# A change to a kernel

A Trainium2 kernel in raw Bass. Each change is traced through the code before it is run; then its result is given, and at the end why.

## The inputs

From the reference program:

~~~python
kernel_name = 'mk_gnn_ffn_d1_gnn_r8_fc1e0b'
~~~

The reference program's inputs, by name, type and shape:

~~~text
x: float32 [12500, 256]
src: int32 [200000]
dst: int32 [200000]
edge_weight: float32 [200000]
L0_gnn_c1_w1: float32 [256, 256]
L0_gnn_c1_b1: float32 [256]
L0_gnn_c1_w2: float32 [256, 256]
L0_gnn_c1_b2: float32 [256]
L0_gnn_c1_g: float32 [256]
L0_gnn_c1_b: float32 [256]
L0_gnn_bn1_g: float32 [256]
L0_gnn_bn1_b: float32 [256]
L0_gnn_c2_w1: float32 [256, 256]
L0_gnn_c2_b1: float32 [256]
L0_gnn_c2_w2: float32 [256, 256]
L0_gnn_c2_b2: float32 [256]
L0_gnn_c2_g: float32 [256]
L0_gnn_c2_b: float32 [256]
L0_gnn_bn2_g: float32 [256]
L0_gnn_bn2_b: float32 [256]
L0_ffn_Wr: float32 [256, 8]
L0_ffn_br: float32 [8]
L0_ffn_W1: float32 [8, 256, 256]
L0_ffn_b1: float32 [8, 256]
L0_ffn_g1: float32 [8, 256]
L0_ffn_be1: float32 [8, 256]
L0_ffn_m1: float32 [8, 256]
L0_ffn_v1: float32 [8, 256]
L0_ffn_W2: float32 [8, 256, 256]
L0_ffn_b2: float32 [8, 256]
L0_ffn_g2: float32 [8, 256]
L0_ffn_be2: float32 [8, 256]
L0_ffn_m2: float32 [8, 256]
L0_ffn_v2: float32 [8, 256]
L0_ffn_Wo: float32 [8, 256, 256]
L0_ffn_bo: float32 [8, 256]
~~~

## The kernel

This version passes the check below. Parts that the changes do not touch are left out, as marked.

~~~python
def build(nc, a, out):
    import math
    import concourse.bass as bass
    from concourse import mybir
    from contextlib import ExitStack
    fp32, f32r, i32 = mybir.dt.float32, mybir.dt.float32r, mybir.dt.int32
    ALU, ACT, AX = mybir.AluOpType, mybir.ActivationFunctionType, mybir.AxisListType
    P = 128
    N, C = a["x"].shape
    E = a["src"].shape[0]
    NX = a["L0_ffn_Wr"].shape[1]
    KC = C // P
    TPC = 4
    CH = TPC * P
    NCH = -(-N // CH)
    ET = -(-E // P)
    GT = 4
    GE = GT * P
    NG = -(-E // GE)
    GB = -(-NG // P)
    GW = GB * P
    TW = NG + NG % 2
    NB = -(-N // P)
# ... lines 24 to 29 left out
    USED = [[3, 2, 1, 0], [3, 2, 1, 0, 4]]
    RUNS = [(m, n, w, win) for w, runs in SHEETS for m, n, win in runs]
    SEGS, SHEET = [], []
    for i, (w, runs) in enumerate(SHEETS):
# ... lines 34 to 40 left out
    SHEET_S = [sum(count for count, w in SHEET[:i]) for i in range(len(SHEET) + 1)]
    FGL = [SEG_G[SHEET_S[len(used)]] for used in USED]
    FG = FGL[1]
    FB = -(-FG // P)
    FR = [min(P, FG - b * P) for b in range(FB)]
    seg_of = [k for k, (n, w, win) in enumerate(SEGS) for _ in range(n)]
    SLOPE, FLOOR = 5, 15
# ... lines 48 to 73 left out
    def sem(name):
        return top.enter_context(nc.semaphore(name))
# ... lines 76 to 97 left out
    ZERO_Q = [q + 5 for q in HOT_Q]
# ... lines 99 to 113 left out
    with top:
        ident = sb(top, "ident", [P, P])
# ... lines 116 to 118 left out
        ones_row = sb(top, "ones_row", [1, P])
# ... lines 120 to 150 left out
        src_col = sb(edges, "src_col", [P, GT * TW], i32)
        rel_col = sb(edges, "rel_col", [P, GT * TW])
        ew_col = sb(edges, "ew_col", [P, GT * TW])
        base_row = sb(edges, "base_row", [1, GW], i32)
        lane = sb(edges, "lane", [P, P])
        far = sb(edges, "far", [1, 1], i32)
        seg_i = sb(edges, "seg_i", [1, len(SEGS)], i32)
        key_col = sb(edges, "key_col", [P, GT * FG])
        low_col = sb(edges, "low_col", [P, GT * FG])
# ... lines 160 to 165 left out
        def first_layer():
            with ExitStack() as s:
# ... lines 168 to 171 left out
                raw = {"src": in_agg(0, i32), "dst": in_agg(1, i32), "ew": in_agg(2)}
                src_f, dst_f = in_agg(3), in_agg(4)
                col_row, rel_row, past_row, key_row, high_row, low_row = (
                    agg[:, 1, i * FB * GE:(i + 1) * FB * GE].rearrange("p (b e) -> p b e", e=GE) for i in range(6))
                high_i = agg[:, 1, 6 * FB * GE:7 * FB * GE].bitcast(i32).rearrange("p (b e) -> p b e", e=GE)
# ... lines 177 to 180 left out
                past_c = sb(s, "past_c", [P, FB])
# ... lines 182 to 185 left out
                seg_row = sb(s, "seg_row", [1, FB * P])
                last_row, win_row = sb(s, "last_row", [1, FB * P]), sb(s, "win_row", [1, FB * P])
                seg_c, shift_c = sb(s, "seg_c", [P, 3 * FB]), sb(s, "shift_c", [P, FB])
                tile_min, window_f = sb(s, "tile_min", [P, FB * GT]), sb(s, "window_f", [P, FB * GT])
                window_i = sb(s, "window_i", [P, FB * GT], i32)
                group_min = sb(s, "group_min", [P, GB])
                group_max = sb(s, "group_max", [P, GB])
                span = sb(s, "span", [P, 1])
                limit = sb(s, "limit", [P, GB])
                base_i = sb(s, "base_i", [GB, P], i32)
                prow = [sb(s, f"prow{i}", [P, P]) for i in range(3)]
                brow = sb(s, "brow", [1, 2 * C])
                X = [sb(s, f"a_x{i}", [P, TPC, C]) for i in range(3)]
# ... lines 199 to 202 left out
                pT = [ps(s, f"a_pt{i}", [P, KC * CH]) for i in range(2)]
# ... lines 204 to 206 left out
                cent_a, cent_v = sem("a_cent_a"), sem("a_cent_v")
                turned, evac = sem("a_turned"), sem("a_evac")
                init, clear = sem("init"), sem("clear")
# ... lines 210 to 233 stand in the diff
                bounds = [(ready[c] + 1, (c + 1) * CH) for c in range(FRONT_C[0], NCH - 1) if ready[c] + 1 < NG]
                least_of_groups = [(FGL[0], bounds[0][0], 0)] + [
                    (lo, hi, node) for (lo, node), (hi, _) in zip(bounds, bounds[1:] + [(NG, N)]) if hi > lo]
                full_blocks, last_groups, last_edges = NG // P, E // GE - (NG // P) * P, E % GE
                n_index = 1 + bool(last_groups) + bool(last_edges)
                with nc.Block() as block:
                    @block.sync
                    def _(g):
                        def load(c):
# ... lines 243 to 245 left out
                            for j, k, r, d in rows(a["x"], c):
                                g.dma_start(X[c % 3][0:r, j:j + k, :], d).then_inc(rows_in[c % 3], 16)
# ... lines 248 to 261 left out
                    def _(g):
                        g.memset(ident[:, :], 0.0).then_inc(init, 1)
                        g.wait_ge(init, 1)
                        g.affine_select(out=ident[:, :], in_=ident[:, :], compare_op=ALU.not_equal, fill=1.0, base=0,
                                        pattern=[[-1, P]], channel_multiplier=1).then_inc(init, 1)
                        g.memset(eps_ln[:, :], LN_EPS).then_inc(init, 1)
                        g.memset(eps_ffn[:, :], FFN_EPS).then_inc(init, 1)
                        g.memset(wr_raw[:, :, :], 0.0).then_inc(init, 1)
                        g.memset(br_col[:, :], 0.0).then_inc(init, 1)
                        g.memset(ones_row[:, :], 1.0).then_inc(init, 1)
                        g.iota(lane[:, :], pattern=[[1, P]], base=0, channel_multiplier=0,
                               allow_small_or_imprecise_dtypes=True).then_inc(init, 1)
                        g.memset(one_col[:, :], 1.0).then_inc(init, 1)
                        g.memset(zero_col[:, :], 0.0).then_inc(init, 1)
# ... lines 276 to 284 left out
                        ins.then_inc(init, 1)
# ... lines 286 to 292 left out
                        g.wait_ge(clear, 3)
                        for n, dram, landed in (("src", a["src"], src_in), ("dst", a["dst"], dst_in),
                                                ("ew", a["edge_weight"], ew_in)):
                            lo = full_blocks * P * GE
                            g.dma_start(raw[n][:, 0:full_blocks, :],
                                        dram[0:lo].rearrange("(b p e) -> p b e", p=P, e=GE)).then_inc(landed, 16)
                            if last_groups:
                                g.dma_start(raw[n][0:last_groups, GB - 1, :],
                                            dram[lo:lo + last_groups * GE].rearrange("(p e) -> p e", e=GE)).then_inc(landed, 16)
                            if last_edges:
                                lo += last_groups * GE
                                g.dma_start(raw[n][last_groups:last_groups + 1, GB - 1, 0:last_edges],
                                            dram[lo:E].rearrange("(p e) -> p e", p=1)).then_inc(landed, 16)
                                if n == "dst":
                                    need = GE - last_edges
                                    g.dma_start(raw[n][last_groups:last_groups + 1, GB - 1, last_edges:GE],
                                                dram[E - need:E].rearrange("(p e) -> p e", p=1)).then_inc(landed, 16)
                        g.wait_ge(init, 6)
                        g.dma_start(bo_sb[:, :], a["L0_ffn_bo"]).then_inc(par_in, 16)
                        g.dma_start(br_col[0:NX, :], a["L0_ffn_br"].rearrange("(p n) -> p n", n=1)).then_inc(par_in, 16)
                        g.dma_start(wr_raw[:, :, 0:NX], a["L0_ffn_Wr"].rearrange("(k p) n -> p k n", p=P)).then_inc(par_in, 16)
                        for i, n in enumerate(conv_names):
                            g.dma_start(prow[2][KC * i:KC * (i + 1), :],
                                        a[n].rearrange("(m p) -> m p", p=P)).then_inc(par_in, 16)
                        for layer in range(2):
                            for i, n in enumerate(("g", "b", "be", "m", "v")):
# ... lines 319 to 324 stand in the diff
                        g.dma_start(w1[:, :, :], conv_weight("w1", 0)).then_inc(w1_in, 16)
                        for l in range(2):
                            g.dma_start(brow[0:1, l * C:(l + 1) * C],
                                        a[f"L0_gnn_c{l + 1}_b1"].rearrange("(p n) -> p n", p=1)).then_inc(bias_in, 16)
                        g.wait_ge(init, 4)
                        for i in range(NCH + 4):
                            c = i - 2
                            if 0 <= c < NCH:
                                g.wait_ge(turned, c + 1)
                                if c >= 2:
                                    g.wait_ge(prod, c - 1)
                                nn = nodes(c)
# ... lines 337 to 342 stand in the diff
                                if c >= 2:
                                    g.wait_ge(turned, c - 1)
                                for j, r in tiles(c)[0:TPC - 1]:
                                    ins = g.activation(Y[c % 2][0:r, j, :], X[c % 3][0:r, j, :], ACT.Identity,
# ... lines 347 to 356 left out
                            if c < NCH:
                                g.wait_ge(aggr, c + 1)
                                for j, k, r in groups(c):
                                    v = mv_of(c)[0:r, j:j + k, 1]
# ... lines 361 to 367 stand in the diff
                                g.wait_ge(idx, SEG)
# ... lines 369 to 392 stand in the diff
                            g.memset(raw[n][:, GB - 1, :], 0).then_inc(clear, 1)
                        for i in range(NCH + 4):
                            c = i - 1
                            if 0 <= c < NCH:
                                if c >= 2:
                                    g.wait_ge(turned, c - 1)
                                if len(tiles(c)) == TPC:
                                    j, r = tiles(c)[TPC - 1]
                                    g.tensor_scalar(Y[c % 2][0:r, j, :], X[c % 3][0:r, j, :], mv_of(c)[0:r, j, 0:1], None,
                                                    ALU.subtract).then_inc(cent_v, 1)
# ... lines 403 to 408 left out
                            if 0 <= c < NCH:
# ... lines 410 to 415 left out
                                for j, r in tiles(c):
                                    ins = g.scalar_tensor_tensor(
                                        H[c % 3][0:r, j, :], pH[c % 2][0:r, j, :], mv_of(c)[0:r, j, 1:2], b1_all[0][0:r, :],
                                        ALU.mult, ALU.add)
                                ins.then_inc(biased, 1)
                            c = i
                            if c < NCH:
                                g.wait_ge(rows_in[c % 3], dma_value(c, 3))
                                for j, r in tiles(c):
                                    ins = g.bn_stats(ST[c % 2][0:r, j, :], X[c % 3][0:r, j, :])
# ... lines 426 to 431 left out
                                for j, k, r in groups(c):
                                    ins = g.tensor_scalar(mv_of(c)[0:r, j:j + k, 2], mv_of(c)[0:r, j:j + k, 0], -1.0, None, ALU.mult)
                                ins.then_inc(minus, 1)
                            if i == 1:
                                flat = pH[1][:, :, :].rearrange("p j n -> p (j n)")
                                g.wait_ge(side_p, BIASES)
                                for l in range(2):
# ... lines 439 to 468 stand in the diff
                                                    flat[0:1, SEG_G[k]:SEG_G[k + m]].rearrange("o (m n) -> o m n", n=n), AX.X, ALU.min)
                                if FG < FB * P:
                                    g.tensor_copy(seg_row[:, FG:FB * P], flat[0:1, FG:FB * P])
                                g.tensor_copy(base_f[:, :], flat[0:GB, 0:P]).then_inc(idx, 1)
                                g.wait_ge(idx, GMIN)
                                for (m, n, w, win), k in zip(RUNS, RUN_S):
                                    g.tensor_copy(seg_row[:, SEG_G[k]:SEG_G[k + m]].rearrange("o (m n) -> o m n", n=n),
                                                  seg_min[:, k:k + m].unsqueeze(2).broadcast_to([1, m, n]))
                                g.tensor_copy(base_i[:, :], base_f[:, :])
# ... lines 478 to 530 stand in the diff
                                for layer in range(2):
                                    ins = g.tensor_reduce(least[:, 1 + layer:2 + layer], seg_min[:, 0:SHEET_S[len(USED[layer])]], AX.X, ALU.max)
                                ins.then_inc(late, 1)
                                g.wait_ge(late, 2)
                                g.tensor_tensor(under_row, least_row, base_r, ALU.subtract)
                                g.tensor_tensor(over_row, base_r, most_row, ALU.subtract)
                                for layer in range(2):
                                    v = least[:, 1 + layer:2 + layer]
                                    ins = g.tensor_scalar(v, v, float(W_SEG - FRONT_C[layer] * CH), None, ALU.add)
                                ins.then_inc(late, 1)
                                g.wait_ge(late, 3)
                                g.tensor_reduce(least[:, 0:1], under_row, AX.X, ALU.max)
                                g.tensor_reduce(least[:, 3:4], over_row, AX.X, ALU.max).then_inc(late, 1)
                                g.wait_ge(late, 4)
                                g.tensor_reduce(least[:, 4:5], least[:, 0:4], AX.X, ALU.max).then_inc(late, 1)
# ... lines 546 to 561 stand in the diff
                                    ins = g.tensor_copy(dst[:, :], pT[(i - 1) % 2][:, k * P:k * P + w])
                                ins.then_inc(par_v, 1)
                        g.wait_ge(base_ld, 16)
                        g.wait_ge(window_st, 16 * FB)
                        g.memset(base_i[0:1, 0:1], 0)
                    @block.tensor
                    def _(g):
                        g.wait_ge(init, 2)
                        for i in range(NCH + 4):
                            c = i - 2
                            if 0 <= c < NCH:
# ... lines 573 to 575 left out
                                if c >= 2:
                                    g.wait_ge(evac, c - 1)
                                if c + 1 == I_REL:
                                    g.wait_ge(idx, GMIN)
# ... lines 580 to 586 stand in the diff
                                    g.wait_ge(par_v, 1)
                                for j, r in tiles(c):
                                    for k in range(KC):
# ... lines 590 to 595 stand in the diff
                                if c == 0:
                                    g.wait_ge(w1_in, 16)
                                if c == 1:
# ... lines 599 to 606 left out
                            if i == 1:
                                flat = pH[1][:, :, :].rearrange("p j n -> p (j n)")
                                g.wait_ge(init, 7)
                                g.wait_ge(bias_in, 32)
# ... lines 611 to 662 stand in the diff
        F0 = [f * GT for f in FGL]
        NTL = [ET - f for f in F0]
        NQL = [NG - f for f in FGL]
# ... lines 666 to 672 left out
        far_sem = {n: sem(f"far_{n}") for n in ("idx", "gathered", "landed", "onehot", "sums", "added", "fixed", "split",
                                                "whole", "turned", "kept", "stored")}
# ... lines 675 to 691 left out
        def hot(layer, t):
            f, j = HOT_G[layer][t // GT], t % GT
            n, w, win = SEGS[seg_of[f]]
# ... lines 695 to 753 left out
        for layer in range(2):
            at = []
            for k in ADD_SEQ[layer]:
                i, j = SEG_AT[k]
                last = unit_at[layer][NB * (USED[layer].index(i) + 1) - 1]
# ... lines 759 to 766 left out
        for layer in range(2):
# ... lines 768 to 770 left out
            at, last = [], ZERO_Q[layer] + 3 - gap
            for c in seq:
                last = max(free[c], last + gap if last + gap < n_q - 4 else last)
# ... lines 774 to 789 left out
        def aggregate(layer):
            with ExitStack() as s:
# ... lines 792 to 840 left out
                def turns(g, start=None, window=None, tile=None, after=None, chunk=None):
# ... lines 842 to 857 left out
                with nc.Block() as block:
                    @block.sync
                    def _(g):
                        if layer == 0:
                            g.wait_ge(window_st, 16 * FB)
# ... lines 863 to 866 left out
                        def load(a):
# ... lines 868 to 870 left out
                            if hg == 0 and i in MADE[layer]:
                                last = made.index(SHEET_S[i + 1] - 1)
# ... lines 873 to 894 left out
                    def _(g):
                        def gather(t):
# ... lines 897 to 900 left out
                            g.indirect_dma_start(G[t % R], None, h_dram[layer], bass.IndirectOffsetOnAxis(
                                ap=src_col[:, col:col + 1], axis=0)).then_inc(ga[t % R], 16)
# ... lines 903 to 907 left out
                        def tile(q, j):
                            g.tensor_copy(far_idx[:, :], src_col[:, bass.ds(q + j * TW, 1)]).then_inc(far_sem["idx"], 1)
# ... lines 910 to 921 left out
                    def _(g):
                        def hot_products(t):
                            f, j, m, w, win = hot(layer, t)
# ... lines 925 to 1006 left out
                    def _(g):
                        def clear(m, part=0, parts=1):
# ... lines 1009 to 1046 left out
                        if layer == 0:
                            for k in range(KC):
                                g.activation(agg[:, k, 0:UPPER[0]], zero_col[:, :].broadcast_to([P, UPPER[0]]), ACT.Copy).then_inc(agg_set, 1)
# ... lines 1050 to 1110 left out
                    def _(g):
# ... lines 1112 to 1121 left out
                        def hot_rows(t):
                            f, j, m, w, win = hot(layer, t)
# ... lines 1124 to 1130 left out
                        def hot_add(t):
                            f, j, m, w, win = hot(layer, t)
# ... lines 1133 to 1150 left out
                        def seg_add(n):
# ... lines 1152 to 1159 left out
                            win = agg[:, :, bass.ds(base, w)]
# ... lines 1161 to 1201 left out
                        for q in range(NQ):
# ... lines 1203 to 1209 left out
                            win = agg[:, :, bass.ds(base, wide)]
# ... lines 1211 to 1249 left out
                        def tile(q, j):
# ... lines 1251 to 1256 left out
                            win = agg[:, :, bass.ds(base, P)]
# ... lines 1258 to 1968 left out
        def sb_right(name, shape, dt=fp32):
            return top.enter_context(nc.sbuf_tensor(name, shape, dt, side="right"))
# ... lines 1971 to 1997 left out
~~~

## The check

Each version is built for the chip and then run in the instruction-level simulator with its race detector on. The run must end, and the outputs must be finite and agree with the reference within bounds. A version can fail by a data race, a semaphore race, a deadlock, NaN or inf, wrong values, a read of memory that it has not written, or a refusal by the build. The simulator fills memory that was never written with NaN and refuses most reads of bytes that still belong to an earlier tile.

## Change 1, to the kernel above

~~~diff
--- before.py
+++ after.py
@@ -210,24 +210,23 @@
                 w1_in, bias_in, par_in = sem("w1_in"), sem("bias_in"), sem("par_in")
                 src_in, dst_in, ew_in = sem("src_in"), sem("dst_in"), sem("ew_in")
                 spread_v = sem("spread_v")
-                idx = sem("idx")
+                idx, edge, spans = sem("idx"), sem("edge"), sem("spans")
                 side_p = sem("side_p")
-                BIASES, MINS, SEG_COLS, SPANS, TURNS = 1, 2, 3, 4, 4
+                BIASES, MINS, SEG_COLS, TURNS = 1, 2, 3, 3
                 turn_a, par_v = sem("turn_a"), sem("par_v")
                 base_st, base_ld = sem("base_st"), sem("base_ld")
                 late = sem("late")
-                SRC, DST, MIN, MAX, HIGH_I, HIGH, LOW = range(1, 8)
-                REL = LOW + GB
-                GMIN = REL + 2
-                (SEG, SEGC, SHIFT, COL, WINDOW, WINDOW_I, TILE_REL, PAST, KEY_IN, PAST_C, KEY, WIDE, FAR_MAX, WIDE_MAX,
-                 SPAN) = range(GMIN + 1, GMIN + 16)
-                SPAN_ALL, FAR = SPAN + 1, SPAN + 3
+                (SRC, DST, HIGH, LOW, REL, GMAX, SHIFT, COL, WINDOW, WINDOW_I, TILE_REL, PAST,
+                 KEY_IN, KEY, WIDE, FAR_MAX, WIDE_MAX) = range(1, 18)
+                MIN, TILE_MIN, MAX, HIGH_I, GMIN, SEG, SEGC, PAST_C = range(1, 9)
+                SPAN, SPAN_ALL, FAR = 1, 2, 4
                 per = (KC * CH) // GE
                 turns = [(what, list(range(lo, min(lo + per, GB))))
                          for lo in range(0, GB, per) for what in ("src", "ew", "dst")] + [("front", [b]) for b in range(FB)]
                 NT = len(turns)
-                I_INDEX, I_REL, I_SEG, I_BASE, I_TURN = 5, 6, 7, 8, 9
-                I_PAR = I_TURN + NT
+                I_INDEX, I_REL, I_SEG, I_TURN = 5, 6, 7, 8
+                I_BASE, I_PAR = I_TURN + NT, I_TURN + NT + 1
+                SPANS = TURNS + NT + 1
                 assert I_PAR < NCH
                 def mv_of(c):
                     return ln1[:, c * TPC:(c + 1) * TPC, :]
@@ -319,6 +318,56 @@
                                 w = NX * KC
                                 g.dma_start(prow[layer][w * i:w * (i + 1), :],
                                             a[f"L0_ffn_{n}{layer + 1}"].rearrange("e (m p) -> (e m) p", p=P)).then_inc(par_in, 16)
+                        low, last, win = (seg_c[:, n * FB:(n + 1) * FB] for n in range(3))
+                        by_tile = [v.rearrange("p b (j e) -> p (b j) e", e=P) for v in (rel_row, col_row)]
+                        g.wait_ge(src_in, 16 * n_index)
+                        g.tensor_copy(src_f[:, :, :], raw["src"][:, :, :]).then_inc(edge, 1)
+                        g.wait_ge(dst_in, 16 * (n_index + bool(last_edges)))
+                        g.tensor_copy(dst_f[:, :, :], raw["dst"][:, :, :]).then_inc(edge, 1)
+                        g.wait_ge(idx, HIGH_I)
+                        g.tensor_copy(high_row, high_i).then_inc(edge, 1)
+                        g.wait_ge(edge, HIGH)
+                        g.scalar_tensor_tensor(low_row, high_row, float(P), src_f[:, 0:FB, :], ALU.mult,
+                                               ALU.subtract).then_inc(edge, 1)
+                        g.wait_ge(idx, MAX)
+                        g.tensor_tensor(dst_f[:, :, :], dst_f[:, :, :], group_min[:, :].unsqueeze(2).broadcast_to([P, GB, GE]),
+                                        ALU.subtract).then_inc(edge, 1)
+                        g.tensor_tensor(group_max[:, :], group_max[:, :], group_min[:, :], ALU.subtract).then_inc(edge, 1)
+                        g.wait_ge(idx, SEGC)
+                        g.tensor_tensor(shift_c[:, :], group_min[:, 0:FB], low, ALU.subtract).then_inc(edge, 1)
+                        g.wait_ge(edge, SHIFT)
+                        g.tensor_tensor(col_row[:, :, :], dst_f[:, 0:FB, :], shift_c[:, :].unsqueeze(2).broadcast_to([P, FB, GE]),
+                                        ALU.add).then_inc(edge, 1)
+                        for b in range(FB):
+                            ins = g.tensor_scalar(window_f[:, b * GT:(b + 1) * GT], tile_min[:, b * GT:(b + 1) * GT],
+                                                  low[:, b:b + 1], last[:, b:b + 1], ALU.subtract, ALU.min)
+                        ins.then_inc(edge, 1)
+                        g.wait_ge(edge, WINDOW)
+                        g.tensor_copy(window_i[:, :], window_f[:, :]).then_inc(edge, 1)
+                        g.tensor_tensor(by_tile[0], by_tile[1], window_f[:, :].unsqueeze(2).broadcast_to([P, FB * GT, P]),
+                                        ALU.subtract).then_inc(edge, 1)
+                        g.wait_ge(edge, TILE_REL)
+                        for b in range(FB):
+                            ins = g.tensor_scalar(past_row[:, b, :], rel_row[:, b, :], win[:, b:b + 1], None, ALU.is_ge)
+                        ins.then_inc(edge, 1)
+                        for b in range(FB):
+                            ins = g.scalar_tensor_tensor(key_row[:, b, :], high_row[:, b, :], win[:, b:b + 1], rel_row[:, b, :],
+                                                         ALU.mult, ALU.add)
+                        ins.then_inc(edge, 1)
+                        g.wait_ge(edge, KEY_IN)
+                        g.scalar_tensor_tensor(key_row, past_row, -65536.0, key_row, ALU.mult, ALU.add).then_inc(edge, 1)
+                        g.wait_ge(edge, KEY)
+                        g.scalar_tensor_tensor(limit[:, :], group_max[:, :], float(SLOPE), limit[:, :], ALU.mult,
+                                               ALU.is_ge).then_inc(edge, 1)
+                        g.wait_ge(edge, WIDE)
+                        g.wait_ge(idx, PAST_C)
+                        for b, r in enumerate(FR):
+                            ins = g.scalar_tensor_tensor(group_max[0:r, b:b + 1], past_c[0:r, b:b + 1], float(P),
+                                                         group_max[0:r, b:b + 1], ALU.mult, ALU.max)
+                        ins.then_inc(edge, 1)
+                        g.wait_ge(edge, FAR_MAX)
+                        g.scalar_tensor_tensor(group_max[:, :], limit[:, :], float(P), group_max[:, :],
+                                               ALU.mult, ALU.max).then_inc(edge, 1)
                     N_PAR = 3 + len(conv_names) + 10
                     @block.scalar
                     def _(g):
@@ -337,6 +386,24 @@
                                 g.activation(YT[c % 2][:, :, 0:nn],
                                              pT[c % 2][:, :].rearrange("p (k n) -> p k n", k=KC)[:, :, 0:nn],
                                              ACT.Copy).then_inc(evac, 1)
+                            if I_TURN <= i < I_TURN + NT:
+                                what, bs = turns[i - I_TURN]
+                                dstbuf = {"src": src_col, "ew": ew_col, "dst": rel_col, "front": None}[what]
+                                g.wait_ge(side_p, TURNS + i - I_TURN + 1)
+                                if what == "front":
+                                    b, r = bs[0], FR[bs[0]]
+                                    for n, x in enumerate((key_col, low_col)):
+                                        ins = g.activation(
+                                            x[:, :].rearrange("p (j f) -> p j f", f=FG)[:, :, b * P:b * P + r],
+                                            pT[(i - 1) % 2][:, n * GE:(n + 1) * GE].rearrange("p (j f) -> p j f", f=P)[:, :, 0:r],
+                                            ACT.Copy)
+                                    bs = []
+                                for n, gb in enumerate(bs):
+                                    ins = g.activation(
+                                        dstbuf[:, :].rearrange("p (j q) -> p j q", q=TW)[:, :, gb * P:min((gb + 1) * P, TW)],
+                                        pT[(i - 1) % 2][:, n * GE:(n + 1) * GE].rearrange("p (j q) -> p j q", q=P)[
+                                            :, :, 0:min(P, TW - gb * P)], ACT.Copy)
+                                ins.then_inc(turn_a, 1)
                             c = i - 1
                             if 0 <= c < NCH:
                                 g.wait_ge(minus, c + 1)
@@ -361,7 +428,7 @@
                                     ins = g.activation(v, v, ACT.Sqrt, bias=eps_ln[0:r, :])
                                 ins.then_inc(sd, 1)
                             if i == I_BASE:
-                                g.wait_ge(idx, WINDOW_I)
+                                g.wait_ge(edge, WINDOW_I)
                                 for b, r in enumerate(FR):
                                     g.dma_start(window_dram[b * P:b * P + r, :], window_i[0:r, b * GT:(b + 1) * GT]).then_inc(window_st, 16)
                             if i == I_SEG:
@@ -369,24 +436,6 @@
                                 g.dma_start(base_dram, base_i[:, :]).then_inc(base_st, 16)
                                 g.wait_ge(base_st, 16)
                                 g.dma_start(base_row[:, :], base_dram.rearrange("(o b) p -> o (b p)", o=1)).then_inc(base_ld, 16)
-                            if I_TURN <= i < I_TURN + NT:
-                                what, bs = turns[i - I_TURN]
-                                dstbuf = {"src": src_col, "ew": ew_col, "dst": rel_col, "front": None}[what]
-                                g.wait_ge(side_p, TURNS + i - I_TURN + 1)
-                                if what == "front":
-                                    b, r = bs[0], FR[bs[0]]
-                                    for n, x in enumerate((key_col, low_col)):
-                                        ins = g.activation(
-                                            x[:, :].rearrange("p (j f) -> p j f", f=FG)[:, :, b * P:b * P + r],
-                                            pT[(i - 1) % 2][:, n * GE:(n + 1) * GE].rearrange("p (j f) -> p j f", f=P)[:, :, 0:r],
-                                            ACT.Copy)
-                                    bs = []
-                                for n, gb in enumerate(bs):
-                                    ins = g.activation(
-                                        dstbuf[:, :].rearrange("p (j q) -> p j q", q=TW)[:, :, gb * P:min((gb + 1) * P, TW)],
-                                        pT[(i - 1) % 2][:, n * GE:(n + 1) * GE].rearrange("p (j q) -> p j q", q=P)[
-                                            :, :, 0:min(P, TW - gb * P)], ACT.Copy)
-                                ins.then_inc(turn_a, 1)
                     @block.vector
                     def _(g):
                         for n in ("src", "dst", "ew"):
@@ -439,30 +488,21 @@
                                     ins = g.tensor_copy(b1_all[l][:, :], flat[:, l * C:(l + 1) * C])
                                 ins.then_inc(spread_v, 1)
                             if i == I_INDEX:
-                                g.wait_ge(clear, 3)
-                                g.wait_ge(src_in, 16 * n_index)
-                                g.tensor_copy(src_f[:, :, :], raw["src"][:, :, :]).then_inc(idx, 1)
-                                g.wait_ge(dst_in, 16 * (n_index + bool(last_edges)))
-                                g.tensor_copy(dst_f[:, :, :], raw["dst"][:, :, :]).then_inc(idx, 1)
-                                g.wait_ge(idx, DST)
+                                g.wait_ge(edge, DST)
                                 g.tensor_reduce(group_min[:, :], dst_f[:, :, :], AX.X, ALU.min).then_inc(idx, 1)
-                                g.tensor_reduce(group_max[:, :], dst_f[:, :, :], AX.X, ALU.max)
                                 g.tensor_reduce(tile_min[:, :], dst_f[:, 0:FB, :].rearrange("p b (j e) -> p (b j) e", e=P), AX.X,
                                                 ALU.min).then_inc(idx, 1)
+                                g.tensor_reduce(group_max[:, :], dst_f[:, :, :], AX.X, ALU.max).then_inc(idx, 1)
                                 g.tensor_single_scalar(high_i, raw["src"][:, 0:FB, :], P.bit_length() - 1,
                                                        ALU.arith_shift_right).then_inc(idx, 1)
-                                g.wait_ge(idx, HIGH_I)
-                                g.tensor_copy(high_row, high_i).then_inc(idx, 1)
-                                g.wait_ge(idx, HIGH)
-                                g.scalar_tensor_tensor(low_row, high_row, float(P), src_f[:, 0:FB, :], ALU.mult,
-                                                       ALU.subtract).then_inc(idx, 1)
+                            if i == I_TURN + NT // 2:
+                                g.wait_ge(edge, KEY_IN)
+                                g.tensor_reduce(past_c[:, :], past_row, AX.X, ALU.max).then_inc(idx, 1)
+                            if i == I_BASE - 1:
+                                g.wait_ge(edge, WIDE_MAX)
+                                g.tensor_reduce(span[:, :], group_max[:, :], AX.X, ALU.max).then_inc(spans, 1)
                             if i == I_REL:
                                 flat = pT[(i - 1) % 2]
-                                g.wait_ge(idx, MAX)
-                                for e in range(GB):
-                                    g.tensor_scalar(dst_f[:, e, :], dst_f[:, e, :], group_min[:, e:e + 1], None,
-                                                    ALU.subtract).then_inc(idx, 1)
-                                g.tensor_tensor(group_max[:, :], group_max[:, :], group_min[:, :], ALU.subtract).then_inc(idx, 1)
                                 g.wait_ge(side_p, MINS)
                                 for (m, n, w, win), k in zip(RUNS, RUN_S):
                                     g.tensor_reduce(seg_min[:, k:k + m],
@@ -478,53 +518,12 @@
                                 g.tensor_copy(seg_i[:, :], seg_min[:, :]).then_inc(idx, 1)
                             if i == I_SEG:
                                 flat = pT[(i - 1) % 2]
-                                low, last, win = (seg_c[:, n * FB:(n + 1) * FB] for n in range(3))
-                                by_tile = [v.rearrange("p b (j e) -> p (b j) e", e=P) for v in (rel_row, col_row)]
                                 g.wait_ge(side_p, SEG_COLS)
                                 g.tensor_copy(seg_c[:, :], flat[:, 0:3 * FB]).then_inc(idx, 1)
-                                g.wait_ge(idx, SEGC)
-                                g.tensor_tensor(shift_c[:, :], group_min[:, 0:FB], low, ALU.subtract).then_inc(idx, 1)
-                                g.wait_ge(idx, SHIFT)
-                                for b in range(FB):
-                                    ins = g.tensor_scalar(col_row[:, b, :], dst_f[:, b, :], shift_c[:, b:b + 1], None, ALU.add)
-                                ins.then_inc(idx, 1)
-                                for b in range(FB):
-                                    ins = g.tensor_scalar(window_f[:, b * GT:(b + 1) * GT], tile_min[:, b * GT:(b + 1) * GT],
-                                                          low[:, b:b + 1], last[:, b:b + 1], ALU.subtract, ALU.min)
-                                ins.then_inc(idx, 1)
-                                g.wait_ge(idx, WINDOW)
-                                g.tensor_copy(window_i[:, :], window_f[:, :]).then_inc(idx, 1)
-                                g.tensor_tensor(by_tile[0], by_tile[1], window_f[:, :].unsqueeze(2).broadcast_to([P, FB * GT, P]),
-                                                ALU.subtract).then_inc(idx, 1)
-                                g.wait_ge(idx, TILE_REL)
-                                for b in range(FB):
-                                    ins = g.tensor_scalar(past_row[:, b, :], rel_row[:, b, :], win[:, b:b + 1], None, ALU.is_ge)
-                                ins.then_inc(idx, 1)
-                                for b in range(FB):
-                                    ins = g.scalar_tensor_tensor(key_row[:, b, :], high_row[:, b, :], win[:, b:b + 1], rel_row[:, b, :],
-                                                                 ALU.mult, ALU.add)
-                                ins.then_inc(idx, 1)
-                                g.wait_ge(idx, KEY_IN)
-                                g.tensor_reduce(past_c[:, :], past_row, AX.X, ALU.max).then_inc(idx, 1)
-                                g.scalar_tensor_tensor(key_row, past_row, -65536.0, key_row, ALU.mult, ALU.add).then_inc(idx, 1)
-                                g.wait_ge(idx, KEY)
-                                g.wait_ge(init, 11)
-                                g.scalar_tensor_tensor(limit[:, :], group_max[:, :], float(SLOPE), limit[:, :], ALU.mult,
-                                                       ALU.is_ge).then_inc(idx, 1)
-                                g.wait_ge(idx, WIDE)
-                                for b, r in enumerate(FR):
-                                    ins = g.scalar_tensor_tensor(group_max[0:r, b:b + 1], past_c[0:r, b:b + 1], float(P),
-                                                                 group_max[0:r, b:b + 1], ALU.mult, ALU.max)
-                                ins.then_inc(idx, 1)
-                                g.wait_ge(idx, FAR_MAX)
-                                g.scalar_tensor_tensor(group_max[:, :], limit[:, :], float(P), group_max[:, :],
-                                                       ALU.mult, ALU.max).then_inc(idx, 1)
-                                g.wait_ge(idx, WIDE_MAX)
-                                g.tensor_reduce(span[:, :], group_max[:, :], AX.X, ALU.max).then_inc(idx, 1)
                             if i == I_BASE:
                                 flat = pT[(i - 1) % 2]
                                 g.wait_ge(side_p, SPANS)
-                                g.tensor_reduce(span[0:1, :], flat[0:1, 0:P], AX.X, ALU.max).then_inc(idx, 1)
+                                g.tensor_reduce(span[0:1, :], flat[0:1, 0:P], AX.X, ALU.max).then_inc(spans, 1)
                                 g.wait_ge(late, 1)
                                 g.wait_ge(base_ld, 16)
                                 g.tensor_copy(base_r, base_row[:, :])
@@ -546,16 +545,16 @@
                                 g.wait_ge(late, 5)
                                 g.tensor_scalar(least[:, 5:6], least[:, 4:5], 0.0, float(P), ALU.is_gt, ALU.mult).then_inc(late, 1)
                                 g.wait_ge(late, 6)
-                                g.wait_ge(idx, SPAN_ALL)
+                                g.wait_ge(spans, SPAN_ALL)
                                 g.tensor_tensor(span[0:1, :], span[0:1, :], least[:, 5:6], ALU.max).then_inc(late, 1)
                                 g.wait_ge(late, 7)
                                 g.tensor_scalar(least[:, 6:7], span[0:1, :], float(P), float(P), ALU.is_ge, ALU.mult).then_inc(late, 1)
                                 g.wait_ge(late, 8)
                                 g.tensor_tensor(span[0:1, :], span[0:1, :], least[:, 6:7], ALU.add).then_inc(late, 1)
                                 g.wait_ge(late, 9)
-                                g.tensor_copy(far[:, :], span[0:1, :]).then_inc(idx, 1)
-                                g.wait_ge(idx, SPAN_ALL + 1)
-                                g.tensor_single_scalar(far[:, :], far[:, :], P.bit_length() - 1, ALU.arith_shift_right).then_inc(idx, 1)
+                                g.tensor_copy(far[:, :], span[0:1, :]).then_inc(spans, 1)
+                                g.wait_ge(spans, SPAN_ALL + 1)
+                                g.tensor_single_scalar(far[:, :], far[:, :], P.bit_length() - 1, ALU.arith_shift_right).then_inc(spans, 1)
                             if i == I_PAR:
                                 g.wait_ge(side_p, TURNS + NT + 1)
                                 for k, (dst, w) in enumerate(((ffn_p[0], 5 * NX * KC), (ffn_p[1], 5 * NX * KC), (conv_p, 10 * KC))):
@@ -580,7 +579,7 @@
                                 if c + 1 == I_SEG:
                                     g.wait_ge(idx, SEGC)
                                 if c + 1 == I_BASE:
-                                    g.wait_ge(idx, SPAN_ALL)
+                                    g.wait_ge(spans, SPAN_ALL)
                                 if I_TURN <= c + 1 < I_TURN + NT:
                                     g.wait_ge(turn_a, c + 1 - I_TURN + 1)
                                 if c + 1 == I_PAR:
@@ -590,6 +589,51 @@
                                         ins = g.transpose(pT[b][:, k * CH + j * P:k * CH + j * P + r],
                                                           Y[b][0:r, j, k * P:(k + 1) * P], ident[0:r, 0:r])
                                 ins.then_inc(turned, 1)
+                            side = pT[(i - 1) % 2]
+                            if i == I_REL:
+                                g.wait_ge(evac, i - 2)
+                                g.wait_ge(idx, MIN)
+                                for b in range(1, FB):
+                                    g.transpose(side[0:1, b * P:(b + 1) * P], group_min[:, b:b + 1], ident[:, :])
+                                g.transpose(side[0:GB, 0:P], group_min[:, :], ident[:, :]).then_inc(side_p, 1)
+                            if i == I_SEG:
+                                g.wait_ge(evac, i - 2)
+                                g.wait_ge(idx, SEG)
+                                g.wait_ge(init, 11)
+                                for n, row in enumerate((seg_row, last_row, win_row)):
+                                    for b in range(FB):
+                                        ins = g.matmul(side[:, n * FB + b:n * FB + b + 1], row[:, b * P:(b + 1) * P], ones_row[:, 0:1],
+                                                       start=True, stop=True)
+                                ins.then_inc(side_p, 1)
+                            if i == I_BASE:
+                                g.wait_ge(evac, i - 2)
+                                g.wait_ge(spans, SPAN)
+                                g.transpose(side[0:1, 0:P], span[:, :], ident[:, :]).then_inc(side_p, 1)
+                            if I_TURN <= i < I_TURN + NT:
+                                what, bs = turns[i - I_TURN]
+                                srcbuf = {"src": src_f, "ew": raw["ew"], "dst": dst_f, "front": None}[what]
+                                g.wait_ge(evac, i - 2)
+                                if what == "ew":
+                                    g.wait_ge(ew_in, 16 * n_index)
+                                g.wait_ge(edge, KEY if what == "front" else REL)
+                                if what == "front":
+                                    b, r = bs[0], FR[bs[0]]
+                                    for n, row in enumerate((key_row, low_row)):
+                                        for j in range(GT):
+                                            ins = g.transpose(side[:, (n * GT + j) * P:(n * GT + j) * P + r],
+                                                              row[0:r, b, j * P:(j + 1) * P], ident[0:r, 0:r])
+                                    bs = []
+                                for n, gb in enumerate(bs):
+                                    for j in range(GT):
+                                        ins = g.transpose(side[:, (n * GT + j) * P:(n * GT + j + 1) * P],
+                                                          srcbuf[:, gb, j * P:(j + 1) * P], ident[:, :])
+                                ins.then_inc(side_p, 1)
+                            if i == I_PAR:
+                                g.wait_ge(evac, i - 2)
+                                g.wait_ge(par_in, 16 * N_PAR)
+                                for k, w in enumerate((5 * NX * KC, 5 * NX * KC, 10 * KC)):
+                                    ins = g.transpose(side[:, k * P:k * P + w], prow[k][0:w, :], ident[0:w, 0:w])
+                                ins.then_inc(side_p, 1)
                             c = i - 3
                             if 0 <= c < NCH:
                                 g.wait_ge(evac, c + 1)
@@ -611,52 +655,6 @@
                                 for l in range(2):
                                     ins = g.matmul(flat[:, l * C:(l + 1) * C], ones_row[:, :], brow[0:1, l * C:(l + 1) * C],
                                                    start=True, stop=True)
-                                ins.then_inc(side_p, 1)
-                            side = pT[(i - 1) % 2]
-                            if i == I_REL:
-                                g.wait_ge(evac, i - 2)
-                                g.wait_ge(idx, MIN)
-                                for b in range(1, FB):
-                                    g.transpose(side[0:1, b * P:(b + 1) * P], group_min[:, b:b + 1], ident[:, :])
-                                g.transpose(side[0:GB, 0:P], group_min[:, :], ident[:, :]).then_inc(side_p, 1)
-                            if i == I_SEG:
-                                g.wait_ge(evac, i - 2)
-                                g.wait_ge(idx, SEG)
-                                g.wait_ge(init, 11)
-                                for n, row in enumerate((seg_row, last_row, win_row)):
-                                    for b in range(FB):
-                                        ins = g.matmul(side[:, n * FB + b:n * FB + b + 1], row[:, b * P:(b + 1) * P], ones_row[:, 0:1],
-                                                       start=True, stop=True)
-                                ins.then_inc(side_p, 1)
-                            if i == I_BASE:
-                                g.wait_ge(evac, i - 2)
-                                g.wait_ge(idx, SPAN)
-                                g.transpose(side[0:1, 0:P], span[:, :], ident[:, :]).then_inc(side_p, 1)
-                            if I_TURN <= i < I_TURN + NT:
-                                what, bs = turns[i - I_TURN]
-                                srcbuf = {"src": src_f, "ew": raw["ew"], "dst": dst_f, "front": None}[what]
-                                g.wait_ge(evac, i - 2)
-                                if what == "ew":
-                                    g.wait_ge(ew_in, 16 * n_index)
-                                if what == "front":
-                                    g.wait_ge(idx, KEY)
-                                if what == "front":
-                                    b, r = bs[0], FR[bs[0]]
-                                    for n, row in enumerate((key_row, low_row)):
-                                        for j in range(GT):
-                                            ins = g.transpose(side[:, (n * GT + j) * P:(n * GT + j) * P + r],
-                                                              row[0:r, b, j * P:(j + 1) * P], ident[0:r, 0:r])
-                                    bs = []
-                                for n, gb in enumerate(bs):
-                                    for j in range(GT):
-                                        ins = g.transpose(side[:, (n * GT + j) * P:(n * GT + j + 1) * P],
-                                                          srcbuf[:, gb, j * P:(j + 1) * P], ident[:, :])
-                                ins.then_inc(side_p, 1)
-                            if i == I_PAR:
-                                g.wait_ge(evac, i - 2)
-                                g.wait_ge(par_in, 16 * N_PAR)
-                                for k, w in enumerate((5 * NX * KC, 5 * NX * KC, 10 * KC)):
-                                    ins = g.transpose(side[:, k * P:k * P + w], prow[k][0:w, :], ident[0:w, 0:w])
                                 ins.then_inc(side_p, 1)
         R, RO = 16, 12
         RG, ROG, AG = R // GT, RO // GT, 2
~~~

### Trace

1. Hunks in order.
 - Constants: new semaphores `edge` and `spans`. `TURNS` becomes 3, `I_BASE` moves behind the turns, and `SPANS = TURNS + NT + 1`.
 - GpSimd: gains the edge arithmetic on src_f, dst_f, high_row, low_row, shift_c, col_row, window_f/i, rel_row, past_row, key_row, limit and group_max.
 - Scalar: the turn copies (pT to src_col, rel_col, ew_col, key_col, low_col) move up, and the window store waits on `edge`.
 - Vector: keeps the reductions into group_min, tile_min, group_max, past_c and span, the high_i shift, and the pT readers. Its span and far increments go to `spans`.
 - Tensor: the guard uses `spans`. The side work on pT[(i-1)%2] moves between the c = i-2 transposes and the c = i-3 products.

2. Names against increments on `edge`. range(1, 18) gives 17 values for 17 names: SRC 1, DST 2, HIGH 3, LOW 4, REL 5, GMAX 6, SHIFT 7, COL 8, WINDOW 9, WINDOW_I 10, TILE_REL 11, PAST 12, KEY_IN 13, KEY 14, WIDE 15, FAR_MAX 16, WIDE_MAX 17. The GpSimd increments in order are two copies (1, 2), high_row 3, low_row 4, dst_f 5, group_max 6, shift_c 7, col_row 8, window_f 9, window_i 10, rel_row 11, past_row 12, key_row 13, key_row 14, limit 15, then group_max 16 and 17. Each matches.

3. `idx`: range(1, 9) has eight names. I_INDEX gives 1 to 4 (min, tile_min, max, high_i), base_f gives GMIN 5, seg_i gives SEG 6, seg_c gives SEGC 7, and past_c gives PAST_C 8. `spans`: the span reduce gives 1, row 0 gives 2, the far copy 3 and the far shift 4. `wait_ge(spans, SPAN_ALL + 1)` is 3, which is right. Whether an unprinted line waits on `idx` with FAR is not visible.

4. Does GpSimd overwrite dst_f while Vector still reduces it? The three reductions are idx 1 to 3. `g.wait_ge(idx, HIGH_I)` is 4 and `g.wait_ge(idx, MAX)` is 3, both before the in-place subtract. That also covers tile_min, which needs the absolute values.
 Vector's read of raw["src"] lost its own src_in and clear waits. `g.wait_ge(edge, DST)` needs both GpSimd copies, and those follow the src_in wait, so the DMA is ordered ahead.

5. Pool-to-Pool dependences. The Trainium skill's GPSIMD page warns that consecutive Pool instructions are not a barrier between cores.
 - low_row reads high_row: wait 3.
 - dst_f and its earlier copy: wait 3 covers 2.
 - col_row reads shift_c: wait 7.
 - rel_row reads col_row and window_f: wait 9.
 - past_row and key_row read rel_row: wait 11.
 - The key_row update: wait 13.
 - limit reads group_max: 14 covers 6.
 - The two group_max updates: 15 and 16.
 Is `limit` itself covered, now that `g.wait_ge(init, 11)` is gone from its reader? GpSimd waits idx SEGC. Vector raised that after `side_p >= SEG_COLS`, which Tensor raised after `g.wait_ge(init, 11)`. The chain holds.
 Operands of the moved work are all SBUF, so the rule against GpSimd in PSUM is not broken.

6. Deadlock? Vector at i=5 waits edge 2, which needs only loads. GpSimd needs idx 4 (i=5), 7 (i=7) and 8 (i = 8 + NT//2). Vector at that trip needs edge 13, which depends only on idx 7. Vector at I_BASE-1 = 7 + NT needs edge 17, which depends on idx 8, raised no later than that trip in program order. Tensor's front turns need edge 14. No cycle appears. GpSimd's DMAs stand before the inserted code, so par_in is not held.

7. pT reuse. At trip i Tensor transposes chunk i-2 into pT[i%2] and uses side pT[(i-1)%2], which held chunk i-3. `g.wait_ge(evac, i - 2)` means that chunk is evacuated, in Scalar's trip i-1. At trip i+1 the chunk transposes go back into that buffer after a guard: GMIN for I_REL, SEGC for I_SEG, `turn_a` for turns, SPAN_ALL for I_BASE, and for I_PAR the wait on par_v. With `c + 1` equal to the earlier trip, each guard fits the new positions.

8. `side_p`, counted by hand on Tensor:
 - i=1 biases: 1.
 - I_REL=6: 2.
 - I_SEG=7: 3.
 - Turns at i=8 to 7+NT: 4 to 3+NT.
 - I_BASE=8+NT: 4+NT.
 - I_PAR=9+NT: 5+NT.
 Waits:
 - BIASES 1, MINS 2 and SEG_COLS 3 match.
 - Scalar's first turn waits TURNS+0+1 = 4, the last 3+NT; both match.
 - Vector at I_BASE waits SPANS = 3+NT+1 = 4+NT; it matches.
 - Vector at I_PAR, in an untouched line: `g.wait_ge(side_p, TURNS + NT + 1)` = 4+NT.
 The parameter transposes raise 5+NT, so this wait does not match.
 Before the change TURNS was 4 with four increments ahead of the turns, and parameters came directly after the turns, so 5+NT was right.

9. What happens at I_PAR? Vector already saw side_p = 4+NT at I_BASE, one trip earlier, so the I_PAR wait passes at once. It then runs `g.tensor_copy(dst[:, :], pT[(i - 1) % 2][:, k * P:k * P + w])`. Tensor's writers of those columns are `g.transpose(side[:, k * P:k * P + w], prow[k][0:w, :], ...)`, after `evac` and `par_in`, and their only increment is the 5+NT nobody awaits.

10. Could another wait order it? Vector's trip-i dealings with Scalar reach at most `turned` for chunk i-2, and Tensor raises that before the side block. The product for chunk i-3 is now issued behind the side block, so a Vector wait on that product in the same trip would order the copy. The lines setting c for the `H` step (403 to 415) are left out. The loops run to NCH+4, so their last trip is NCH+3. A deepest stage of c = i-4 fits that; c = i-3 would need only NCH+3 trips. With c = i-4 the product awaited comes from Tensor's trip i-1, before the parameter transposes, and nothing orders the pair.

11. Consequence: Vector reads a PSUM buffer that TensorE may be writing, in the same bank and quadrants. The Trainium skill's PSUM page calls simultaneous access of that kind a collision. Stale contents could also give wrong parameters, but the unordered pair is met first.

12. Weighing: the remaining moves close by their counts. The fault is the I_PAR wait, one below the value its producer raises. A data race on pT is forecast, with wrong values as the weaker consequence. The remaining doubt lies in the unprinted stage index and in whether GpSimd accepts every moved operation.

Verdict before the run: it fails with a data race (chance of passing: 6 in 100).

### Result

The version was refused by the build.

~~~text
ValueError: I-293: Engine Pool is invalid for TensorScalarPtr instruction. Must be DVE. A scalar_tensor_tensor runs only on the Vector engine (DVE), and the compiler refuses the program. Use nc.vector.scalar_tensor_tensor
  line 1993, in kernel: build(nc, aps, out)
  line 1962, in build: first_layer()
  line 260, in first_layer: @block.gpsimd
  line 330, in _: g.scalar_tensor_tensor(low_row, high_row, float(P), src_f[:, 0:FB, :], ALU.mult,
~~~

## Why change 1 failed

Another version passed the same check. Against the failing version (the hunks that bear on the fault; one other is left out):

~~~diff
--- before.py
+++ after.py
@@ -216,9 +216,8 @@
                 turn_a, par_v = sem("turn_a"), sem("par_v")
                 base_st, base_ld = sem("base_st"), sem("base_ld")
                 late = sem("late")
-                (SRC, DST, HIGH, LOW, REL, GMAX, SHIFT, COL, WINDOW, WINDOW_I, TILE_REL, PAST,
-                 KEY_IN, KEY, WIDE, FAR_MAX, WIDE_MAX) = range(1, 18)
-                MIN, TILE_MIN, MAX, HIGH_I, GMIN, SEG, SEGC, PAST_C = range(1, 9)
+                (SRC, DST, HIGH, HIGH_N, LOW, REL, SHIFT, COL, WINDOW, WINDOW_I, TILE_REL, KEY_HIGH, PAST, KEY_IN, KEY) = range(1, 16)
+                MIN, TILE_MIN, MAX, HIGH_I, GMIN, SEG, SEGC, GMAX, PAST_C, WIDE, FAR_MAX, WIDE_MAX = range(1, 13)
                 SPAN, SPAN_ALL, FAR = 1, 2, 4
                 per = (KC * CH) // GE
                 turns = [(what, list(range(lo, min(lo + per, GB))))
@@ -327,12 +326,12 @@
                         g.wait_ge(idx, HIGH_I)
                         g.tensor_copy(high_row, high_i).then_inc(edge, 1)
                         g.wait_ge(edge, HIGH)
-                        g.scalar_tensor_tensor(low_row, high_row, float(P), src_f[:, 0:FB, :], ALU.mult,
-                                               ALU.subtract).then_inc(edge, 1)
+                        g.tensor_scalar(low_row, high_row, float(P), None, ALU.mult).then_inc(edge, 1)
+                        g.wait_ge(edge, HIGH_N)
+                        g.tensor_tensor(low_row, low_row, src_f[:, 0:FB, :], ALU.subtract).then_inc(edge, 1)
                         g.wait_ge(idx, MAX)
                         g.tensor_tensor(dst_f[:, :, :], dst_f[:, :, :], group_min[:, :].unsqueeze(2).broadcast_to([P, GB, GE]),
                                         ALU.subtract).then_inc(edge, 1)
-                        g.tensor_tensor(group_max[:, :], group_max[:, :], group_min[:, :], ALU.subtract).then_inc(edge, 1)
                         g.wait_ge(idx, SEGC)
                         g.tensor_tensor(shift_c[:, :], group_min[:, 0:FB], low, ALU.subtract).then_inc(edge, 1)
                         g.wait_ge(edge, SHIFT)
@@ -346,28 +345,16 @@
                         g.tensor_copy(window_i[:, :], window_f[:, :]).then_inc(edge, 1)
                         g.tensor_tensor(by_tile[0], by_tile[1], window_f[:, :].unsqueeze(2).broadcast_to([P, FB * GT, P]),
                                         ALU.subtract).then_inc(edge, 1)
-                        g.wait_ge(edge, TILE_REL)
                         for b in range(FB):
-                            ins = g.tensor_scalar(past_row[:, b, :], rel_row[:, b, :], win[:, b:b + 1], None, ALU.is_ge)
+                            ins = g.tensor_scalar(key_row[:, b, :], high_row[:, b, :], win[:, b:b + 1], None, ALU.mult)
                         ins.then_inc(edge, 1)
+                        g.wait_ge(edge, KEY_HIGH)
                         for b in range(FB):
-                            ins = g.scalar_tensor_tensor(key_row[:, b, :], high_row[:, b, :], win[:, b:b + 1], rel_row[:, b, :],
-                                                         ALU.mult, ALU.add)
+                            ins = g.tensor_scalar(past_row[:, b, :], rel_row[:, b, :], win[:, b:b + 1], -65536.0, ALU.is_ge, ALU.mult)
                         ins.then_inc(edge, 1)
+                        g.tensor_tensor(key_row, key_row, rel_row[:, :, :], ALU.add).then_inc(edge, 1)
                         g.wait_ge(edge, KEY_IN)
-                        g.scalar_tensor_tensor(key_row, past_row, -65536.0, key_row, ALU.mult, ALU.add).then_inc(edge, 1)
-                        g.wait_ge(edge, KEY)
-                        g.scalar_tensor_tensor(limit[:, :], group_max[:, :], float(SLOPE), limit[:, :], ALU.mult,
-                                               ALU.is_ge).then_inc(edge, 1)
-                        g.wait_ge(edge, WIDE)
-                        g.wait_ge(idx, PAST_C)
-                        for b, r in enumerate(FR):
-                            ins = g.scalar_tensor_tensor(group_max[0:r, b:b + 1], past_c[0:r, b:b + 1], float(P),
-                                                         group_max[0:r, b:b + 1], ALU.mult, ALU.max)
-                        ins.then_inc(edge, 1)
-                        g.wait_ge(edge, FAR_MAX)
-                        g.scalar_tensor_tensor(group_max[:, :], limit[:, :], float(P), group_max[:, :],
-                                               ALU.mult, ALU.max).then_inc(edge, 1)
+                        g.tensor_tensor(key_row, key_row, past_row, ALU.add).then_inc(edge, 1)
                     N_PAR = 3 + len(conv_names) + 10
                     @block.scalar
                     def _(g):
@@ -496,10 +483,23 @@
                                 g.tensor_single_scalar(high_i, raw["src"][:, 0:FB, :], P.bit_length() - 1,
                                                        ALU.arith_shift_right).then_inc(idx, 1)
                             if i == I_TURN + NT // 2:
-                                g.wait_ge(edge, KEY_IN)
-                                g.tensor_reduce(past_c[:, :], past_row, AX.X, ALU.max).then_inc(idx, 1)
+                                g.tensor_tensor(group_max[:, :], group_max[:, :], group_min[:, :], ALU.subtract).then_inc(idx, 1)
+                                g.wait_ge(edge, PAST)
+                                g.tensor_reduce(past_c[:, :], past_row, AX.X, ALU.min).then_inc(idx, 1)
+                                g.wait_ge(init, 11)
+                                g.wait_ge(idx, GMAX)
+                                g.scalar_tensor_tensor(limit[:, :], group_max[:, :], float(SLOPE), limit[:, :], ALU.mult,
+                                                       ALU.is_ge).then_inc(idx, 1)
+                                g.wait_ge(idx, WIDE)
+                                for b, r in enumerate(FR):
+                                    ins = g.scalar_tensor_tensor(group_max[0:r, b:b + 1], past_c[0:r, b:b + 1], -P / 65536.0,
+                                                                 group_max[0:r, b:b + 1], ALU.mult, ALU.max)
+                                ins.then_inc(idx, 1)
+                                g.wait_ge(idx, FAR_MAX)
+                                g.scalar_tensor_tensor(group_max[:, :], limit[:, :], float(P), group_max[:, :],
+                                                       ALU.mult, ALU.max).then_inc(idx, 1)
                             if i == I_BASE - 1:
-                                g.wait_ge(edge, WIDE_MAX)
+                                g.wait_ge(idx, WIDE_MAX)
                                 g.tensor_reduce(span[:, :], group_max[:, :], AX.X, ALU.max).then_inc(spans, 1)
                             if i == I_REL:
                                 flat = pT[(i - 1) % 2]
~~~

The change moved edge arithmetic from `@block.vector` to `@block.gpsimd`, six `g.scalar_tensor_tensor` call sites included: one for `low_row`, two for `key_row`, one for `limit`, two for `group_max`. In that block `g` is the Pool engine. The deciding rule comes from the message: a scalar_tensor_tensor "runs only on the Vector engine (DVE)". The build stops at the first of the six, `g.scalar_tensor_tensor(low_row, high_row, float(P), src_f[:, 0:FB, :], ALU.mult,`. No semaphore value or operand plays a part. In the passing kernel the same calls stood in the vector block, and that placement protected them.

The repair cures this rather than silencing a check. `low_row` becomes a `tensor_scalar` multiply, a wait on `HIGH_N`, and a `tensor_tensor` subtract. `key_row` is built from `tensor_scalar` and `tensor_tensor` adds, with -65536 folded into `past_row`. The `limit` and `group_max` calls return to Vector on `idx`. Since `past_row` is now 0 or -65536, `past_c` takes a min and the factor becomes `-P / 65536.0`, which gives P times the old flag. The renumbering fits: `edge` ends at `KEY` 15 and `idx` at `WIDE_MAX` 12.

On a chip. The build refuses this version, so no program exists and nothing reaches a chip.

The trace in hindsight. Step 5 went wrong. It walked through Pool-to-Pool dependences of the moved work and settled legality with "Operands of the moved work are all SBUF, so the rule against GpSimd in PSUM is not broken". That tests the memory and leaves open whether Pool accepts the instruction. Step 12 named this doubt, "whether GpSimd accepts every moved operation", yet still forecast a race. The diff showed the same `scalar_tensor_tensor` calls removed under `@block.vector` and added under the Pool block. An engine check per instruction kind was due there, because a refusal at build comes before any run.

Steps 8 and 9 counted rightly: the untouched `g.wait_ge(side_p, TURNS + NT + 1)` is 4+NT while the parameter transposes raise 5+NT. Whether the passing version changes this wait is not visible, since one of its hunks is left out. The race itself is not run. Step 7 listed the I_PAR guard on `par_v` as fitting.

To carry over. When instructions move from the Vector block to the GpSimd block, check each instruction kind against what Pool accepts before tracing semaphores; SBUF operands alone do not make a `scalar_tensor_tensor` legal there. When an increment is inserted ahead of an old wait, recount every wait written as a sum of constants.
